# A change to a kernel

A Trainium2 kernel in raw Bass for eight cores. Each change is traced through the code before it is run; then its result is given, and at the end why.

## The inputs

From the reference program:

~~~python
kernel_name = 'mk_flamingo_gated_d1_seqx_r8_2c33f2'
~~~

The reference program's inputs, by name, type and shape, before any split over the cores:

~~~text
x: float32 [128, 64, 128]
ctx_1024: float32 [128, 64, 128]
mask_BxS2_ff1: float32 [128, 64]
g_xattn: float32 [1]
g_ffn: float32 [1]
L0_xattn_wq: float32 [128, 128]
L0_xattn_bq: float32 [128]
L0_xattn_wk: float32 [128, 128]
L0_xattn_bk: float32 [128]
L0_xattn_wv: float32 [128, 128]
L0_xattn_bv: float32 [128]
L0_ffn_gate_w: float32 [16, 128]
L0_ffn_expert_bias: float32 [16]
L0_ffn_w1: float32 [16, 128, 128]
L0_ffn_w2: float32 [16, 128, 128]
L0_ffn_w3: float32 [16, 128, 128]
L0_ffn_sw1: float32 [128, 128]
L0_ffn_sw2: float32 [128, 128]
L0_ffn_sw3: float32 [128, 128]
~~~

## The kernel

This version passes the check below. Parts that the changes do not touch are left out, as marked.

~~~python
from contextlib import ExitStack
import numpy as np
import concourse.bass as bass
from concourse import mybir
F32 = mybir.dt.float32
F32R = mybir.dt.float32r
F16 = mybir.dt.float16
U32 = mybir.dt.uint32
ALU = mybir.AluOpType
ACT = mybir.ActivationFunctionType
AX_X = mybir.AxisListType.X
CORES = 8
BATCH_ALL, SEQ, DIM = 128, 64, 128
HEADS, DH = 16, 8
EXPERTS, TOP_K = 16, 4
BATCH = BATCH_ALL // CORES
TOKENS = BATCH * SEQ
TILES = TOKENS // 128
QT = 256
QB, QTILES = QT // SEQ, QT // 128
QUARTERS = TOKENS // QT
PROJ = ((0, 1), (1, 2), (2, 4))
CHUNKS = ((0, 2), (2, 4))
GROUPS, GH = 4, 4
PAIRS = HEADS // 2
TERMS = 3
SROWS = TERMS * 32 + 2
KROWS = SROWS + 2
VCOLS = 2 * DH + 1
STEPS = EXPERTS + 1
RING = 4
GATE_GROUPS = ((0, 1), (1, 3), (3, 7), (7, 11), (11, EXPERTS))
WARM = 7
SHIFT = 16.0
SHIFT_PAIR = float(np.full(2, SHIFT, np.float16).view(np.float32)[0])
SCALE = float(1.0 / np.sqrt(DH))
EPS = 1e-5
NEVER = 1e30
PIECES = ((0, 3), (3, 8), (8, 13), (13, STEPS))
PACK_A = {"wk3": GROUPS * 96, "bk3": GROUPS, "ident": 128}
PACK_B = {"wq3": GROUPS * 96, "wv": DIM, "bq3": GROUPS, "head": GH, "tanh_in": 2, "bv": DIM, "ebias": EXPERTS,
          "ids": EXPERTS, "gateT": EXPERTS, "wq": DIM, "wk": DIM, "bq": 1, "bk": 1}
def attend(q, fill):
    def ahead(step, quarter, *batches):
        if quarter >= QUARTERS:
            return []
        return [(step, quarter * QB + b) for b in batches] if batches else [(step, quarter)]
    n = 2 * QTILES * q
    early = q > 0
    third = ahead("scores", q + 1, 2) + ahead("max", q + 1, 2)
    fourth = ahead("scores", q + 1, 3) + ahead("max", q + 1, 3)
    slots = [[("st", n), ("st", n + 1)],
             [("st", n + 2)] + ahead("scores", q + 1, 0, 1) if q == 1 else third + [("st", n + 2)],
             ([("st", n + 3)] + third + fourth if q == 1 else fourth + [("st", n + 3)]) + ahead("neg", q + 1) + [("pv", n)],
             ahead("maxT", q + 1) + (ahead("diag", q + 2) if early else []),
             [("pv", n + 1), ("norm", 2 * q)],
             [("pv", n + 2)] + (ahead("scores", q + 2, 0) if early else []),
             [("pv", n + 3)] + (ahead("scores", q + 2, 1) if early else ahead("diag", q + 2)) +
             ([("norm", 2 * q + 1)] if q + 1 < QUARTERS else []),
             ahead("max", q + 2, 0, 1)]
    if q == 0:
        slots[2:4] = [fourth + [("st", n + 3)] + ahead("neg", q + 1), ahead("maxT", q + 1) + [("pv", n)]]
    if q == CHUNKS[0][1]:
        slots[1:4] = [third + fourth + ahead("neg", q + 1), [("st", n + 2)] + ahead("maxT", q + 1) + [("st", n + 3)], [("pv", n)]]
        slots[5:] = []
    return [step for i, slot in enumerate(slots) for step in slot + fill.get(i, [])]
def schedule():
    s = [("ln1_stats", 0), ("ln1_scale", 0), ("k_fast", 0), ("xT", 0), ("ln1_stats", 1), ("q_fast", 0), ("diag", 0)]
    s += [("q_slow", 1), ("k_slow", 1), ("q_rest", 1), ("k_rest", 1), ("q_stack", 1), ("k_stack", 1), ("scores", 0)]
    s += [("scores", 1), ("w_high", 0), ("max", 0), ("max", 1), ("scores", 2), ("scores", 3)]
    s += [("w_high", 1), ("w_high", 2), ("k_slow", 2), ("max", 2), ("max", 3)]
    s += [("neg", 0), ("maxT", 0), ("w_rest", 0), ("ln1_scale", 1), ("k_rest", 2), ("small", 0), ("v", 0), ("v_sum", 0), ("xT", 1)]
    s += [("q_slow", 2), ("v_split", 0), ("diag", 1), ("q_rest", 2)]
    s += attend(0, {0: [("scores", 4), ("scores", 5), ("max", 4), ("max", 5)],
                    3: [("q_stack", 2), ("k_stack", 2), ("v", 1), ("v_sum", 1)], 5: [("v_split", 1)], 6: [("w2_load", 0), ("w_rest", 1)]})
    s += attend(1, {0: [("w_rest", 2)], 2: [("v", 2)], 3: [("v_sum", 2), ("w2_high", 0), ("v_split", 2), ("ln2_stats", 0), ("w2_high", 1),
                                       ("w2_high", 2)]})
    s += attend(2, {1: [("ln2_stats", 1), ("w2_rest", 0), ("w2_rest", 1), ("w2_rest", 2)],
                    2: [("ln2_scale", 0), ("ln2_scale", 1)],
                    3: [("x2T", 0), ("x2T", 1), ("x2_rest", 0), ("x2_rest", 1)]})
    s += attend(3, {0: [("logits", 0)] + [("router", 0, part) for part in range(6)], 1: [("pv", 10), ("pv", 11)],
                    2: [("w_high", 3), ("gexp", 0), ("silu_table", 0), ("up", 0, 0), ("router", 0, 6), ("router", 0, 7)],
                    3: [("norm", 5), ("up", 0, 1), ("gateT", 0)], 5: [("up", 1, 0)]})
    table = {(0, 0): [("w_rest", 3)], (0, 1): [("w2_high", 3), ("norm", TILES - 1), ("ln2_stats", 2)],
             (0, 2): [("ln2_scale", 2), ("ln2_stats", 3)], (0, 3): [("ln2_scale", 3), ("w2_rest", 3)],
             (0, 4): [("x2T", 2)], (0, 5): [("x2_rest", 2), ("x2T", 3)], (0, 6): [("x2_rest", 3)],
             (0, 8): [("logits", 1), ("router", 1, 0), ("router", 1, 1)], (0, 9): [("router", 1, 2), ("router", 1, 3)],
             (0, 10): [("router", 1, 4)], (0, 11): [("router", 1, 5)],
             (0, 12): [("gexp", 1), ("router", 1, 6), ("router", 1, 7)], (0, 15): [("gateT", 1)],
             (1, 4): [("y", 0)], (1, 6): [("out", 0)]}
    for c in range(len(CHUNKS)):
        for step in range(STEPS):
            s += table.get((c, step), []) + [("ffn", c, step)]
    return s + [("downs", 1), ("y", 1), ("out", 1)]
def after(eng, sem, count):
    if count > 0:
        eng.wait_ge(sem, count)
def build(nc, x, ctxT, mask, pack_a, pack_b, w1T, w2T, w3T, out):
    with ExitStack() as ctx:
        def sb(name, shape, dt=F32):
            return ctx.enter_context(nc.sbuf_tensor(name, shape, dt))
        def sem(name):
            return ctx.enter_context(nc.semaphore(name))
        def sems(name, n):
            return [sem(f"{name}{i}") for i in range(n)]
        x_t = x.rearrange("b s d -> (b s) d").rearrange("(t p) d -> p t d", p=128)
        out_t = out.rearrange("b s d -> (b s) d").rearrange("(t p) d -> p t d", p=128)
        mask_scr = nc.dram_tensor("mask_scr", [2, TOKENS], F16, kind="Internal").ap()
        q_scr, k_scr = (nc.dram_tensor(n, [128, 2, TOKENS], F16, kind="Internal").ap() for n in ("q_scr", "k_scr"))
        gate_scr = nc.dram_tensor("gate_scr", [EXPERTS, TOKENS], F32, kind="Internal").ap()
        pack_a_s, pack_b_s = sb("pack_a_s", list(pack_a.shape)), sb("pack_b_s", list(pack_b.shape))
        const = {}
        for pack, widths in ((pack_a_s, PACK_A), (pack_b_s, PACK_B)):
            at = 0
            for name, width in widths.items():
                const[name] = pack[:, at:at + width]
                at += width
        wk3, bk3, ident = (const[n] for n in PACK_A)
        wq3, wv, bq3, head, tanh_in, bv, ebias, ids, gateT, wq, wk, bq, bk = (const[n] for n in PACK_B)
        id16 = sb("id16", [128, 128], F16)
        tanh_s, bv_s = sb("tanh_s", [128, 2]), sb("bv_s", [128, DIM])
        mask_s = sb("mask_s", [BATCH, SEQ])
        mask_h, mask_l = sb("mask_h", [BATCH, SEQ], F16), sb("mask_l", [BATCH, SEQ], F16)
# ... lines 124 to 129 left out
        att, x2, out_s = x1, xn, x_s
# ... lines 131 to 133 left out
        ctx_s, xnT = sb("ctx_s", [128, TOKENS]), sb("xnT", [128, TOKENS])
        LATE = TOKENS - QT * PROJ[0][1]
# ... lines 136 to 149 left out
        lg, biased, chosen, masked, shifted, gexp, gate = (
            sb(n, [128, TILES, EXPERTS]) for n in ("lg", "biased", "chosen", "masked", "shifted", "gexp", "gate"))
        top8, top8_at = sb("top8", [128, TILES, 8]), sb("top8_at", [128, TILES, 8], U32)
        top_at = sb("top_at", [128, TILES, 8])
        hit = sb("hit", [128, TOP_K, TILES, EXPERTS])
        top, gsum, ginv = (sb(n, [128, TILES]) for n in ("top", "gsum", "ginv"))
        gateTr = xnT[0:EXPERTS, :]
        CH = QT * max(b - a for a, b in CHUNKS)
        gated_hid = prob[2:4]
        silu, hid = ([m[:, 2 * i:2 * i + 2, :].rearrange("p r n -> p (r n)").bitcast(F32) for i in range(2)]
                          for m in (probs_l, probs_h))
        u_h, u_l = ([sb(f"{n}{i}", [128, CH], F32R) for i in range(3)] for n in ("u_h", "u_l"))
        gate_b = sb("gate_b", [128, EXPERTS, CH])
        STAGED = 3 * STEPS * 128
        staged = gate_b.rearrange("p e t -> p (e t)")[:, EXPERTS * CH - STAGED:]
        w1_in, w3_in, w2_in = (staged[:, i * STEPS * 128:(i + 1) * STEPS * 128].rearrange("p (e i) -> p e i", i=128)
                               for i in range(3))
        yT = v_s.rearrange("p t d -> p (t d)")[:, 0:CH]
        bank = [ctx.enter_context(nc.psum_tensor(f"bank{i}", [128, 512], F32)) for i in range(8)]
        H1, H3, Y, O, W, M = (0, 1), (2, 4), (3, 5), 4, (5, 6), 7
        K_BANKS = (0, 1, 2, 3)
        Q_BANKS = (4, 5, 6, 0)
        KEY_BANKS = (None, 7, 4)
        V_BANKS = (3, 2, 2)
        X2_BANKS = (2, 7, 5, 6)
        OUT_BANKS = (6, 7)
        def out_bank(t):
            return Y[0] if t % 2 else O
        d_pack_a, d_pack_b, d_mask, d_mask_scr, d_mask_k = (
            sem(n) for n in ("d_pack_a", "d_pack_b", "d_mask", "d_mask_scr", "d_mask_k"))
        d_x, d_ctx, d_out = sems("d_x", len(CHUNKS)), sems("d_ctx", len(PROJ)), sem("d_out")
        d_w1, d_w3, d_w2 = sems("d_w1_", len(PIECES)), sems("d_w3_", len(PIECES)), sem("d_w2")
        d_q_scr, d_q, d_k_scr, d_k = sem("d_q_scr"), sem("d_q"), sem("d_k_scr"), sem("d_k")
        d_max, d_scr = sems("d_max", QUARTERS), sem("d_scr")
        d_gate = sems("d_gate", len(GATE_GROUPS))
        c_tanh, c_mask, c_id16, c_gate, c_bv = (
            sem(f"c_{n}") for n in ("tanh", "mask", "id16", "gate", "bv"))
        z_stack, z_v, z_ones = sem("z_stack"), sem("z_v"), sem("z_ones")
        w_hi, w_lo, w2_hi, w2_lo = (sem(n) for n in ("w_hi", "w_lo", "w2_hi", "w2_lo"))
        ln_stats, ln_mv, ln_ve, ln_rs, ln_neg, ln_shift, ln1_xn, ln2_x2 = (
# ... lines 190 to 192 left out
        k3_mm, k3_hi, k3_lo, q3_mm, q3_hi, q3_lo = (
            sem(n) for n in ("k3_mm", "k3_hi", "k3_lo", "q3_mm", "q3_hi", "q3_lo"))
        q_mm, q_hi, q_lo, k_mm, k_hi, k_lo = (sem(n) for n in ("q_mm", "q_hi", "q_lo", "k_mm", "k_hi", "k_lo"))
# ... lines 196 to 199 left out
            sem(f"a_{n}") for n in ("st_mm", "p_exp", "p_lo", "pv_mm", "o_inv", "o_norm", "x1_add"))
        x2_t, x2_hi, x2_lo, lg_mm, r_chain, r_exp, g_done, g_t, g_c = (
            sem(f"r_{n}") for n in ("x2_t", "x2_hi", "x2_lo", "lg_mm", "chain", "exp", "done", "g_t", "g_c"))
        h1_mm, h3_mm, f_silu, f_hid, f_gated, f_uh, f_ul, w2_mm = (
            sem(f"f_{n}") for n in ("h1_mm", "h3_mm", "silu", "hid", "gated", "uh", "ul", "w2_mm"))
        y_c, y_t, y_out = sem("t_y_c"), sem("t_y_t"), sem("t_y_out")
        STACK = TERMS * 16
        LAST = STEPS * len(CHUNKS) - 1
        ROUTER, ROUTER_EXP = 13, 11
        def tiles(part):
            return range(part[0] * QTILES, part[1] * QTILES)
        def tile_slice(part):
            return slice(part[0] * QTILES, part[1] * QTILES)
        def cols(part):
            return slice(part[0] * QT, part[1] * QT)
        def width(part):
            return QT * (part[1] - part[0])
        def late(part):
            return slice(cols(part).start - width(PROJ[0]), cols(part).stop - width(PROJ[0]))
        def proj_of(q):
            return next(i for i, (a, b) in enumerate(PROJ) if a <= q < b)
        def chunk_of(q):
            return next(i for i, (a, b) in enumerate(CHUNKS) if a <= q < b)
        def expert(f):
            c, s = divmod(f, STEPS)
            return s - 1 if c == 0 else (s + 1) % STEPS - 1
        def gated_ready(eng, f):
            if expert(f) < 0:
                eng.wait_ge(f_hid, f + 1)
            else:
                eng.wait_ge(f_gated, gated(f + 1))
        def probs_done(eng, f):
            if f < 2:
                eng.wait_ge(pv_mm, 2 * TILES - RING + 2 * f + 2)
                eng.wait_ge(p_lo, 2 * TILES - 1 + f)
        def gated(f):
            return sum(expert(i) >= 0 for i in range(f))
        def v_view(m, t, b):
            return m[64 * b:64 * b + 64, t, :, b * VCOLS:b * VCOLS + 2 * DH]
        def v_rows(t, b):
            return v_s[64 * b:64 * b + 64, t, :].rearrange("p t (a d) -> p t a d", a=PAIRS)
        def half_tiles(c, half):
            a = CHUNKS[c][0] * QTILES + half * QTILES
            return slice(a, a + QTILES)
        def diag_slot(q):
            return slice(q % 2 * QB, q % 2 * QB + QB)
        def stack_batches(q):
            return q_stack[0:SROWS, :, q * QT:(q + 1) * QT].rearrange("r g (b n) -> r b g n", n=SEQ)
        def spread_maxima(eng, q):
            eng.wait_ge(m_c, q + 1)
            eng.dma_start(
                q_diag[SROWS:KROWS, diag_slot(q), :, :, :].rearrange("h b g (a j) s -> h (b g a) (j s)", j=2),
                maxT_s[:, q, :]).then_inc(d_max[q], 16)
        block = ctx.enter_context(nc.Block())
        @block.sync
        def _(sp):
            def load_x(i):
                sp.dma_start(x_s[:, tile_slice(CHUNKS[i]), :], x_t[:, tile_slice(CHUNKS[i]), :]).then_inc(d_x[i], 16)
            def load_ctx(i):
                sp.dma_start(ctx_s[:, cols(PROJ[i])], ctxT[:, cols(PROJ[i])]).then_inc(d_ctx[i], 16)
            def load_weights(n):
                a, b = PIECES[n]
                for w_in, w, landed in ((w1_in, w1T, d_w1[n]), (w3_in, w3T, d_w3[n])):
                    sp.dma_start(w_in[:, a:b, :], w.rearrange("p (e i) -> p e i", i=128)[:, a:b, :]).then_inc(landed, 16)
# ... lines 264 to 280 left out
            for step, n, *more in schedule():
# ... lines 282 to 286 left out
                if step in ("q_stack", "k_stack"):
# ... lines 288 to 292 left out
                    for r, part in enumerate(terms):
                        sp.dma_start(stack[32 * r:32 * r + 32, :, at],
                                     scr[:, part, at].rearrange("(g p) n -> p g n", p=32)).then_inc(landed, 16)
                if step == "maxT" and n > 1:
                    spread_maxima(sp, n)
                if step == "w2_load":
                    sp.wait_ge(d_max[1], 16)
                    sp.dma_start(w2_in[:, :, :], w2T.rearrange("p (e i) -> p e i", i=128)).then_inc(d_w2, 16)
                if step == "gateT":
                    at = cols(CHUNKS[n])
                    sp.wait_ge(g_c, n + 1)
                    sp.dma_start(gate_scr[:, at], gateTr[:, at]).then_inc(d_scr, 16)
                    sp.wait_ge(d_scr, 16 * (n + 1))
                    for experts, landed in zip(GATE_GROUPS, d_gate):
                        group = slice(*experts)
                        if n == 0 and group.stop * CH > EXPERTS * CH - STAGED:
                            sp.wait_ge(w_lo, 2 * len(PIECES))
                            if group.stop * CH > EXPERTS * CH - STAGED // 3:
                                sp.wait_ge(w2_lo, len(PIECES))
                        if n > 0:
                            sp.wait_ge(f_gated, EXPERTS * (n - 1) + group.stop)
                        sp.dma_start(gate_b[:, group, :], gate_scr[group, at].partition_broadcast(128)).then_inc(landed, 16)
                if step == "out":
                    for half in range(2):
                        at = half_tiles(n, half)
                        sp.wait_ge(y_out, 2 * n + half + 1)
                        sp.dma_start(out_t[:, at, :], out_s[:, at, :]).then_inc(d_out, 16)
            sp.wait_ge(d_out, 2 * 16 * len(CHUNKS))
        @block.tensor
        def _(pe):
            frees = {}
            def take(i, semaphore, count):
                if i in frees:
                    pe.wait_ge(*frees[i])
                frees[i] = (semaphore, count)
                return bank[i]
            def down(f):
                c, s = divmod(f, STEPS)
                w = expert(f) + 1
                if s == 0:
                    take(Y[c], y_c, 2 * c + 2)
                if c == 0 and w in [a for a, _ in PIECES]:
                    pe.wait_ge(w2_lo, [a for a, _ in PIECES].index(w) + 1)
                pe.wait_ge(f_uh, f + 1)
                pe.matmul(bank[Y[c]][:, 0:CH], w2_h[:, w, :], u_h[f % 3][:, :], start=(s == 0), stop=False)
                pe.matmul(bank[Y[c]][:, 0:CH], w2_l[:, w, :], u_h[f % 3][:, :], start=False, stop=False)
                pe.wait_ge(f_ul, f + 1)
                pe.matmul(bank[Y[c]][:, 0:CH], w2_h[:, w, :], u_l[f % 3][:, :], start=False,
                          stop=(s == STEPS - 1)).then_inc(w2_mm, 1)
            taken = []
            def up(f, which):
                c, w = f // STEPS, expert(f) + 1
                at = cols(CHUNKS[c])
                if which == 0:
                    pe.wait_ge(x2_lo, CHUNKS[c][1])
                    if c == 0 and w in [a for a, _ in PIECES]:
                        pe.wait_ge(w_lo, 2 * [a for a, _ in PIECES].index(w) + 2)
                    dst, hi, lo, done = take(H1[f % 2], f_silu, f + 1), w1_h, w1_l, h1_mm
                else:
                    dst, hi, lo, done = take(H3[f % 2], f_hid, f + 1), w3_h, w3_l, h3_mm
                pe.matmul(dst[:, :], hi[:, w, :], x2_h[:, at], start=True, stop=False)
                pe.matmul(dst[:, :], lo[:, w, :], x2_h[:, at], start=False, stop=False)
                pe.matmul(dst[:, :], hi[:, w, :], x2_l[:, at], start=False, stop=True).then_inc(done, 1)
            pe.wait_ge(z_v, 1)
            for _ in range(WARM):
                pe.matmul(bank[M][:, :], v_l[:, 0, 0:4, :].rearrange("p a c -> p (a c)")[:, 0:128],
                          v_l.rearrange("p t a c -> p (t a c)")[:, 0:512], start=True, stop=True)
            for step, n, *more in schedule():
# ... lines 361 to 457 left out
                    last.then_inc(lg_mm, 1)
                if step == "gateT":
                    pe.wait_ge(g_done, n + 1)
                    dst = take(M, g_c, n + 1)
                    for i, t in enumerate(tiles(CHUNKS[n])):
                        last = pe.transpose(dst[0:EXPERTS, i * 128:(i + 1) * 128], gate[:, t, :], ident)
                    last.then_inc(g_t, 1)
                if step == "ffn":
                    s, = more
# ... lines 467 to 470 left out
                        down(f - 3)
                    if (f, 1) not in taken:
                        up(f, 1)
                if step == "up":
                    up(n, more[0])
                    taken.append((n, more[0]))
                if step == "downs":
                    for f in range(LAST - 3, LAST + 1):
                        down(f)
                if step == "out":
                    for half, i in enumerate(OUT_BANKS):
                        pe.wait_ge(y_c, 2 * n + half + 1)
                        dst = take(i, y_out, 2 * n + half + 1)
                        for j in range(QTILES):
                            t = half * QTILES + j
                            last = pe.transpose(dst[:, j * 128:(j + 1) * 128], yT[:, t * 128:(t + 1) * 128], ident)
                        last.then_inc(y_t, 1)
        @block.scalar
        def _(act):
# ... lines 490 to 493 left out
            def round_u(f):
                gated_ready(act, f)
                after(act, w2_mm, f - 2)
                act.activation(u_h[f % 3][:, :], gated_hid[f % 2][:, :], ACT.Copy).then_inc(f_uh, 1)
            for step, n, *more in schedule():
# ... lines 499 to 514 left out
                if step == "q_fast":
                    act.wait_ge(d_pack_b, 16)
                    for g in range(GROUPS):
                        act.wait_ge(q3_mm, g + 1)
                        act.activation(q_stack[0:96, g, cols(PROJ[0])], bank[Q_BANKS[g]][0:96, 0:width(PROJ[0])],
                                       ACT.Identity, bias=bq3[0:96, g:g + 1]).then_inc(q3_hi, 1)
                    act.activation(tanh_s[:, :], tanh_in, ACT.Tanh).then_inc(c_tanh, 1)
                if step == "w_high":
                    at = slice(*PIECES[n])
                    for w_in, hi, landed in ((w1_in, w1_h, d_w1[n]), (w3_in, w3_h, d_w3[n])):
                        act.wait_ge(landed, 16)
                        act.activation(hi[:, at, :], w_in[:, at, :], ACT.Copy).then_inc(w_hi, 1)
                if step == "w2_high":
                    at = slice(*PIECES[n])
# ... lines 529 to 554 left out
                if step == "x2T":
                    act.wait_ge(x2_t, n + 1)
                    act.activation(x2_h[:, n * QT:(n + 1) * QT], bank[X2_BANKS[n]][:, 0:QT], ACT.Copy).then_inc(x2_hi, 1)
                if step == "gexp":
                    at = tile_slice(CHUNKS[n])
                    act.wait_ge(r_chain, ROUTER * n + ROUTER_EXP)
                    act.activation(gexp[:, at, :], shifted[:, at, :], ACT.Silu if n else ACT.Exp).then_inc(r_exp, 1)
                if step == "gateT":
                    act.wait_ge(g_t, n + 1)
                    act.wait_ge(q3_lo, GROUPS)
                    act.wait_ge(q_mm, len(PROJ) - 1)
                    act.activation(gateTr[:, cols(CHUNKS[n])], bank[M][0:EXPERTS, 0:CH], ACT.Copy).then_inc(g_c, 1)
                if step == "ffn":
                    f = STEPS * n + more[0]
                    probs_done(act, f)
                    act.wait_ge(h1_mm, f + 1)
                    after(act, f_hid, f - 1)
                    act.activation(silu[f % 2][:, :], bank[H1[f % 2]][:, :], ACT.Silu).then_inc(f_silu, 1)
                    if f > 0:
                        round_u(f - 1)
# ... lines 575 to 587 left out
        def _(dve):
# ... lines 589 to 604 left out
            def normalise(part):
                dve.wait_ge(ln_rs, n_ln[0])
                for t in tiles(part):
                    last = dve.tensor_scalar(xn[:, t, :], x_s[:, t, :], mv[:, 0, t, 0:1], rs[:, 0, t:t + 1],
                                             ALU.subtract, ALU.mult)
                last.then_inc(ln1_xn, 1)
            n_chain = [0]
            def router(c, part):
                ts, nt = tile_slice(CHUNKS[c]), len(tiles(CHUNKS[c]))
                def link(ins):
                    ins.then_inc(r_chain, 1)
                    n_chain[0] += 1
                    dve.wait_ge(r_chain, n_chain[0])
                def over_tokens(a):
                    return a.unsqueeze(1).to_broadcast([128, nt, EXPERTS])
                def over_experts(a):
                    return a.unsqueeze(2).to_broadcast([128, nt, EXPERTS])
# ... lines 622 to 658 left out
                elif part == 7:
                    link(dve.tensor_reduce(gsum[:, ts], gexp[:, ts, :], AX_X, ALU.add))
                    link(dve.reciprocal(ginv[:, ts], gsum[:, ts]))
                    dve.tensor_tensor(gate[:, ts, :], gexp[:, ts, :], over_experts(ginv[:, ts]), ALU.mult).then_inc(g_done, 1)
            def rest_u(f):
                dve.wait_ge(f_uh, f + 1)
                dve.tensor_tensor(u_l[f % 3][:, :], gated_hid[f % 2][:, :], u_h[f % 3][:, :].bitcast(F32),
                                  ALU.subtract).then_inc(f_ul, 1)
            for step, n, *more in schedule():
                if step == "k_fast":
                    dve.wait_ge(d_mask, 16)
                    dve.tensor_scalar(mask_s[:, :], mask_s[:, :], -1.0, 10000.0 / SCALE / SHIFT, ALU.add,
                                      ALU.mult).then_inc(c_mask, 1)
                    dve.wait_ge(c_mask, 1)
                    dve.tensor_copy(mask_h[:, :], mask_s[:, :]).then_inc(c_mask, 1)
                    dve.wait_ge(c_mask, 2)
                    dve.tensor_tensor(mask_l[:, :], mask_s[:, :], mask_h[:, :], ALU.subtract).then_inc(c_mask, 1)
# ... lines 676 to 772 left out
                if step == "ffn":
                    s, = more
                    f = STEPS * n + s
                    probs_done(dve, f)
                    dve.wait_ge(h3_mm, f + 1)
                    dve.wait_ge(f_silu, f + 1)
                    if expert(f) < 0:
                        after(dve, f_ul, f - 1)
                        dst = gated_hid[f % 2]
                    else:
                        after(dve, f_gated, gated(f - 1))
                        dst = hid[f % 2]
                    dve.tensor_tensor(dst[:, :], silu[f % 2][:, :], bank[H3[f % 2]][:, :], ALU.mult).then_inc(f_hid, 1)
                    if f > 0:
                        rest_u(f - 1)
                if step == "downs":
                    rest_u(LAST)
                if step == "out":
                    for half, i in enumerate(OUT_BANKS):
                        at = half_tiles(n, half)
                        dve.wait_ge(y_t, 2 * n + half + 1)
                        dve.tensor_tensor(out_s[:, at, :], bank[i][:, 0:QT].rearrange("p (t d) -> p t d", d=DIM),
                                          x1[:, at, :], ALU.add).then_inc(y_out, 1)
        @block.gpsimd
        def _(pool):
            for m in (v_l, v_h):
                pool.memset(m.rearrange("p t a c -> p (t a c)").bitcast(F32), 0.0).then_inc(z_v, 1)
            pool.memset(mhalf[:, :], -0.5).then_inc(z_half, 1)
            pool.wait_ge(z_half, 1)
            for i, m in enumerate((q_stack, k_stack)):
                pool.memset(m[TERMS * 32:KROWS, :, :].rearrange("r g t -> r (g t)").bitcast(F32),
                            SHIFT_PAIR).then_inc(z_stack, 1)
                pool.wait_ge(z_stack, i + 1)
            n_ln = [0]
            def inverse_deviation(which, part):
                ts = tile_slice(part)
                n_ln[0] += 1
                pool.wait_ge(ln_ve, n_ln[0])
                pool.tensor_tensor(rs[:, which, ts], ve[:, which, ts], mhalf[:, 0:len(tiles(part))],
                                   ALU.pow).then_inc(ln_rs, 1)
            for step, n, *more in schedule():
                if step == "ln1_stats":
                    inverse_deviation(0, CHUNKS[n])
                if step == "ln2_stats":
                    inverse_deviation(1, (n, n + 1))
                    ts = tile_slice((n, n + 1))
                    pool.wait_ge(ln_rs, n_ln[0])
                    pool.wait_ge(ln_neg, n + 1)
                    pool.tensor_tensor(shift[:, ts], neg_mean[:, ts], rs[:, 1, ts], ALU.mult).then_inc(ln_shift, 1)
                if step == "xT" and n == 0:
                    pool.wait_ge(d_pack_a, 16)
                    pool.tensor_copy(id16[:, :], ident).then_inc(c_id16, 1)
                if step == "v_split":
                    at = tile_slice(PROJ[n])
                    pool.wait_ge(v_hi, n + 1)
                    for b in range(2):
                        pool.tensor_tensor(v_view(v_l, at, b), v_rows(at, b), v_view(v_h, at, b),
                                           ALU.subtract).then_inc(v_lo, 1)
                        pool.wait_ge(v_lo, 2 * n + b + 1)
                if step == "w_rest":
                    at = slice(*PIECES[n])
                    for i, (w_in, hi, lo) in enumerate(((w1_in, w1_h, w1_l), (w3_in, w3_h, w3_l))):
                        pool.wait_ge(w_hi, 2 * n + i + 1)
                        pool.tensor_tensor(lo[:, at, :], w_in[:, at, :], hi[:, at, :].bitcast(F32),
                                           ALU.subtract).then_inc(w_lo, 1)
                if step == "st":
                    pool.wait_ge(p_exp, n + 1)
                    after(pool, pv_mm, n + 1 - RING)
                    pool.tensor_tensor(prob_l[n % RING][:, :], prob[n % RING][:, :], prob_h[n % RING][:, :],
                                       ALU.subtract).then_inc(p_lo, 1)
                if step == "norm":
                    pool.wait_ge(o_norm, n + 1)
                    pool.tensor_tensor(x1[:, n, :], x_s[:, n, :], att[:, n, :], ALU.add).then_inc(x1_add, 1)
                if step == "ffn" and expert(STEPS * n + more[0]) >= 0:
                    f = STEPS * n + more[0]
                    e = expert(f)
                    for experts, landed in zip(GATE_GROUPS, d_gate):
                        if e == experts[0]:
                            pool.wait_ge(landed, 16 * (n + 1))
                    probs_done(pool, f)
                    pool.wait_ge(f_hid, f + 1)
                    after(pool, f_ul, f - 1)
                    pool.tensor_tensor(gated_hid[f % 2][:, :], hid[f % 2][:, :], gate_b[:, e, :], ALU.mult).then_inc(f_gated, 1)
def kernel(x, ctx_1024, mask_BxS2_ff1, g_xattn, g_ffn, L0_xattn_wq, L0_xattn_bq, L0_xattn_wk, L0_xattn_bk,
           L0_xattn_wv, L0_xattn_bv, L0_ffn_gate_w, L0_ffn_expert_bias, L0_ffn_w1, L0_ffn_w2, L0_ffn_w3,
           L0_ffn_sw1, L0_ffn_sw2, L0_ffn_sw3):
    import concourse.bacc as bacc
    from concourse.bass_utils import run_bass_kernel_spmd
    def turned(w, shared_w):
        w = np.concatenate([np.asarray(shared_w)[None], np.asarray(w)], 0)
        return w.transpose(2, 0, 1).reshape(w.shape[2], -1)
    def threefold(a):
        a = np.asarray(a).reshape(-1, GROUPS, 1, 32)
        return np.broadcast_to(a, (a.shape[0], GROUPS, TERMS, 32)).reshape(a.shape[0], -1)
    def spread(a):
        a = np.asarray(a).reshape(1, -1)
        return np.broadcast_to(a, (128, a.shape[1]))
    def padded(a):
        return np.concatenate([a, np.zeros((128 - a.shape[0], a.shape[1]), np.float32)], 0)
    rows = np.arange(SROWS)
    head_rows = np.where(rows[:, None] < 32 * TERMS, rows[:, None] % 32 // DH == np.arange(GH), True)
    parts = {
        "ident": np.eye(128, dtype=np.float32),
        "wk3": threefold(np.asarray(L0_xattn_wk).T), "wq3": threefold(np.asarray(L0_xattn_wq).T),
        "bk3": padded(threefold(np.asarray(L0_xattn_bk)[None]).reshape(GROUPS, -1).T),
        "bq3": padded(threefold(np.asarray(L0_xattn_bq)[None]).reshape(GROUPS, -1).T),
        "wq": np.asarray(L0_xattn_wq).T, "wk": np.asarray(L0_xattn_wk).T, "wv": np.asarray(L0_xattn_wv).T,
        "bq": np.asarray(L0_xattn_bq).reshape(DIM, 1), "bk": np.asarray(L0_xattn_bk).reshape(DIM, 1),
        "bv": spread(L0_xattn_bv), "ebias": spread(L0_ffn_expert_bias),
        "tanh_in": np.concatenate([spread(g_xattn), spread(g_ffn)], 1),
        "head": padded(head_rows.astype(np.float32)), "ids": spread(np.arange(EXPERTS, dtype=np.float32)),
        "gateT": np.asarray(L0_ffn_gate_w).T,
    }
    shared = {
        "pack_a": np.concatenate([parts[n] for n in PACK_A], 1),
        "pack_b": np.concatenate([parts[n] for n in PACK_B], 1),
        "w1T": turned(L0_ffn_w1, L0_ffn_sw1), "w2T": turned(L0_ffn_w2, L0_ffn_sw2),
        "w3T": turned(L0_ffn_w3, L0_ffn_sw3),
    }
    x, ctx_1024, mask = (np.asarray(a) for a in (x, ctx_1024, mask_BxS2_ff1))
    feeds = []
    for c in range(CORES):
        mine = slice(c * BATCH, (c + 1) * BATCH)
        own = {"x": x[mine], "ctxT": ctx_1024[mine].reshape(TOKENS, DIM).T, "mask": mask[mine]}
        feeds.append({name: np.ascontiguousarray(a) for name, a in {**own, **shared}.items()})
    nc = bacc.Bacc("TRN2", target_bir_lowering=False, num_devices=1)
    args = {name: nc.dram_tensor(f"in_{name}", a.shape, mybir.dt.from_np(a.dtype), kind="ExternalInput").ap()
            for name, a in feeds[0].items()}
    out = nc.dram_tensor("out_dram", (BATCH, SEQ, DIM), F32, kind="ExternalOutput").ap()
    build(nc, out=out, **args)
    arrays = [{f"in_{name}": a for name, a in f.items()} for f in feeds]
    r = run_bass_kernel_spmd(nc, arrays, core_ids=list(range(CORES)))
    return np.concatenate([r.results[c]["out_dram"] for c in range(CORES)], axis=0)
~~~

## The check

Each version is built for the chip and then run in the instruction-level simulator with its race detector on. The run must end, and the outputs must be finite and agree with the reference within bounds. A version can fail by a data race, a semaphore race, a deadlock, NaN or inf, wrong values, a read of memory that it has not written, or a refusal by the build. The simulator fills memory that was never written with NaN and refuses most reads of bytes that still belong to an earlier tile.

## Change 1, to the kernel above

~~~diff
--- before.py
+++ after.py
@@ -5,6 +5,7 @@
 F32 = mybir.dt.float32
 F32R = mybir.dt.float32r
 F16 = mybir.dt.float16
+BF16 = mybir.dt.bfloat16
 U32 = mybir.dt.uint32
 ALU = mybir.AluOpType
 ACT = mybir.ActivationFunctionType
@@ -29,7 +30,7 @@
 VCOLS = 2 * DH + 1
 STEPS = EXPERTS + 1
 RING = 4
-GATE_GROUPS = ((0, 1), (1, 3), (3, 7), (7, 11), (11, EXPERTS))
+GROWS = 3 * EXPERTS
 WARM = 7
 SHIFT = 16.0
 SHIFT_PAIR = float(np.full(2, SHIFT, np.float16).view(np.float32)[0])
@@ -39,7 +40,7 @@
 PIECES = ((0, 3), (3, 8), (8, 13), (13, STEPS))
 PACK_A = {"wk3": GROUPS * 96, "bk3": GROUPS, "ident": 128}
 PACK_B = {"wq3": GROUPS * 96, "wv": DIM, "bq3": GROUPS, "head": GH, "tanh_in": 2, "bv": DIM, "ebias": EXPERTS,
-          "ids": EXPERTS, "gateT": EXPERTS, "wq": DIM, "wk": DIM, "bq": 1, "bk": 1}
+          "ids": EXPERTS, "pick": EXPERTS, "gateT": EXPERTS, "wq": DIM, "wk": DIM, "bq": 1, "bk": 1}
 def attend(q, fill):
     def ahead(step, quarter, *batches):
         if quarter >= QUARTERS:
@@ -107,7 +108,6 @@
         out_t = out.rearrange("b s d -> (b s) d").rearrange("(t p) d -> p t d", p=128)
         mask_scr = nc.dram_tensor("mask_scr", [2, TOKENS], F16, kind="Internal").ap()
         q_scr, k_scr = (nc.dram_tensor(n, [128, 2, TOKENS], F16, kind="Internal").ap() for n in ("q_scr", "k_scr"))
-        gate_scr = nc.dram_tensor("gate_scr", [EXPERTS, TOKENS], F32, kind="Internal").ap()
         pack_a_s, pack_b_s = sb("pack_a_s", list(pack_a.shape)), sb("pack_b_s", list(pack_b.shape))
         const = {}
         for pack, widths in ((pack_a_s, PACK_A), (pack_b_s, PACK_B)):
@@ -116,8 +116,8 @@
                 const[name] = pack[:, at:at + width]
                 at += width
         wk3, bk3, ident = (const[n] for n in PACK_A)
-        wq3, wv, bq3, head, tanh_in, bv, ebias, ids, gateT, wq, wk, bq, bk = (const[n] for n in PACK_B)
-        id16 = sb("id16", [128, 128], F16)
+        wq3, wv, bq3, head, tanh_in, bv, ebias, ids, pick, gateT, wq, wk, bq, bk = (const[n] for n in PACK_B)
+        id16, idb = sb("id16", [128, 128], F16), sb("idb", [128, 128], BF16)
         tanh_s, bv_s = sb("tanh_s", [128, 2]), sb("bv_s", [128, DIM])
         mask_s = sb("mask_s", [BATCH, SEQ])
         mask_h, mask_l = sb("mask_h", [BATCH, SEQ], F16), sb("mask_l", [BATCH, SEQ], F16)
@@ -153,17 +153,15 @@
         top_at = sb("top_at", [128, TILES, 8])
         hit = sb("hit", [128, TOP_K, TILES, EXPERTS])
         top, gsum, ginv = (sb(n, [128, TILES]) for n in ("top", "gsum", "ginv"))
-        gateTr = xnT[0:EXPERTS, :]
+        gate3 = sb("gate3", [128, TILES, 3, EXPERTS], BF16)
+        gate3T = sb("gate3T", [GROWS, TOKENS], BF16)
+        rows_of = sb("rows_of", [GROWS, EXPERTS, 128], BF16)
         CH = QT * max(b - a for a, b in CHUNKS)
         gated_hid = prob[2:4]
         silu, hid = ([m[:, 2 * i:2 * i + 2, :].rearrange("p r n -> p (r n)").bitcast(F32) for i in range(2)]
                           for m in (probs_l, probs_h))
         u_h, u_l = ([sb(f"{n}{i}", [128, CH], F32R) for i in range(3)] for n in ("u_h", "u_l"))
-        gate_b = sb("gate_b", [128, EXPERTS, CH])
-        STAGED = 3 * STEPS * 128
-        staged = gate_b.rearrange("p e t -> p (e t)")[:, EXPERTS * CH - STAGED:]
-        w1_in, w3_in, w2_in = (staged[:, i * STEPS * 128:(i + 1) * STEPS * 128].rearrange("p (e i) -> p e i", i=128)
-                               for i in range(3))
+        w1_in, w3_in, w2_in = (sb(n, [128, STEPS, 128]) for n in ("w1_in", "w3_in", "w2_in"))
         yT = v_s.rearrange("p t d -> p (t d)")[:, 0:CH]
         bank = [ctx.enter_context(nc.psum_tensor(f"bank{i}", [128, 512], F32)) for i in range(8)]
         H1, H3, Y, O, W, M = (0, 1), (2, 4), (3, 5), 4, (5, 6), 7
@@ -171,8 +169,9 @@
         Q_BANKS = (4, 5, 6, 0)
         KEY_BANKS = (None, 7, 4)
         V_BANKS = (3, 2, 2)
-        X2_BANKS = (2, 7, 5, 6)
-        OUT_BANKS = (6, 7)
+        X2_BANKS = (2, 7, 7, 7)
+        G_BANKS = ((6, 5), (6, 3))
+        OUT_BANKS = ((7, 7), (0, 1))
         def out_bank(t):
             return Y[0] if t % 2 else O
         d_pack_a, d_pack_b, d_mask, d_mask_scr, d_mask_k = (
@@ -180,10 +179,9 @@
         d_x, d_ctx, d_out = sems("d_x", len(CHUNKS)), sems("d_ctx", len(PROJ)), sem("d_out")
         d_w1, d_w3, d_w2 = sems("d_w1_", len(PIECES)), sems("d_w3_", len(PIECES)), sem("d_w2")
         d_q_scr, d_q, d_k_scr, d_k = sem("d_q_scr"), sem("d_q"), sem("d_k_scr"), sem("d_k")
-        d_max, d_scr = sems("d_max", QUARTERS), sem("d_scr")
-        d_gate = sems("d_gate", len(GATE_GROUPS))
-        c_tanh, c_mask, c_id16, c_gate, c_bv = (
-            sem(f"c_{n}") for n in ("tanh", "mask", "id16", "gate", "bv"))
+        d_max = sems("d_max", QUARTERS)
+        c_tanh, c_mask, c_id16, c_idb, c_rows, c_gate, c_bv = (
+            sem(f"c_{n}") for n in ("tanh", "mask", "id16", "idb", "rows", "gate", "bv"))
         z_stack, z_v, z_ones = sem("z_stack"), sem("z_v"), sem("z_ones")
         w_hi, w_lo, w2_hi, w2_lo = (sem(n) for n in ("w_hi", "w_lo", "w2_hi", "w2_lo"))
         ln_stats, ln_mv, ln_ve, ln_rs, ln_neg, ln_shift, ln1_xn, ln2_x2 = (
@@ -200,12 +198,12 @@
             sem(f"a_{n}") for n in ("st_mm", "p_exp", "p_lo", "pv_mm", "o_inv", "o_norm", "x1_add"))
         x2_t, x2_hi, x2_lo, lg_mm, r_chain, r_exp, g_done, g_t, g_c = (
             sem(f"r_{n}") for n in ("x2_t", "x2_hi", "x2_lo", "lg_mm", "chain", "exp", "done", "g_t", "g_c"))
-        h1_mm, h3_mm, f_silu, f_hid, f_gated, f_uh, f_ul, w2_mm = (
-            sem(f"f_{n}") for n in ("h1_mm", "h3_mm", "silu", "hid", "gated", "uh", "ul", "w2_mm"))
+        h1_mm, h3_mm, g_mm, f_silu, f_hid, f_gated, f_uh, f_ul, w2_mm = (
+            sem(f"f_{n}") for n in ("h1_mm", "h3_mm", "g_mm", "silu", "hid", "gated", "uh", "ul", "w2_mm"))
         y_c, y_t, y_out = sem("t_y_c"), sem("t_y_t"), sem("t_y_out")
         STACK = TERMS * 16
         LAST = STEPS * len(CHUNKS) - 1
-        ROUTER, ROUTER_EXP = 13, 11
+        ROUTER, ROUTER_EXP = 17, 11
         def tiles(part):
             return range(part[0] * QTILES, part[1] * QTILES)
         def tile_slice(part):
@@ -298,20 +296,6 @@
                 if step == "w2_load":
                     sp.wait_ge(d_max[1], 16)
                     sp.dma_start(w2_in[:, :, :], w2T.rearrange("p (e i) -> p e i", i=128)).then_inc(d_w2, 16)
-                if step == "gateT":
-                    at = cols(CHUNKS[n])
-                    sp.wait_ge(g_c, n + 1)
-                    sp.dma_start(gate_scr[:, at], gateTr[:, at]).then_inc(d_scr, 16)
-                    sp.wait_ge(d_scr, 16 * (n + 1))
-                    for experts, landed in zip(GATE_GROUPS, d_gate):
-                        group = slice(*experts)
-                        if n == 0 and group.stop * CH > EXPERTS * CH - STAGED:
-                            sp.wait_ge(w_lo, 2 * len(PIECES))
-                            if group.stop * CH > EXPERTS * CH - STAGED // 3:
-                                sp.wait_ge(w2_lo, len(PIECES))
-                        if n > 0:
-                            sp.wait_ge(f_gated, EXPERTS * (n - 1) + group.stop)
-                        sp.dma_start(gate_b[:, group, :], gate_scr[group, at].partition_broadcast(128)).then_inc(landed, 16)
                 if step == "out":
                     for half in range(2):
                         at = half_tiles(n, half)
@@ -353,6 +337,14 @@
                 pe.matmul(dst[:, :], hi[:, w, :], x2_h[:, at], start=True, stop=False)
                 pe.matmul(dst[:, :], lo[:, w, :], x2_h[:, at], start=False, stop=False)
                 pe.matmul(dst[:, :], hi[:, w, :], x2_l[:, at], start=False, stop=True).then_inc(done, 1)
+            def gate_rows(f):
+                c, e = f // STEPS, expert(f)
+                if e < 0:
+                    return
+                pe.wait_ge(g_c, c + 1)
+                pe.wait_ge(c_rows, 1)
+                dst = take(G_BANKS[c][e % 2], f_gated, gated(f + 1))
+                pe.matmul(dst[:, :], rows_of[:, e, :], gate3T[:, cols(CHUNKS[c])], start=True, stop=True).then_inc(g_mm, 1)
             pe.wait_ge(z_v, 1)
             for _ in range(WARM):
                 pe.matmul(bank[M][:, :], v_l[:, 0, 0:4, :].rearrange("p a c -> p (a c)")[:, 0:128],
@@ -458,9 +450,11 @@
                     last.then_inc(lg_mm, 1)
                 if step == "gateT":
                     pe.wait_ge(g_done, n + 1)
+                    pe.wait_ge(c_idb, 1)
                     dst = take(M, g_c, n + 1)
                     for i, t in enumerate(tiles(CHUNKS[n])):
-                        last = pe.transpose(dst[0:EXPERTS, i * 128:(i + 1) * 128], gate[:, t, :], ident)
+                        last = pe.transpose(dst[0:GROWS, :].bitcast(BF16)[:, i * 128:(i + 1) * 128],
+                                            gate3[:, t, :, :].rearrange("p r e -> p (r e)"), idb[:, :])
                     last.then_inc(g_t, 1)
                 if step == "ffn":
                     s, = more
@@ -471,6 +465,7 @@
                         down(f - 3)
                     if (f, 1) not in taken:
                         up(f, 1)
+                    gate_rows(f)
                 if step == "up":
                     up(n, more[0])
                     taken.append((n, more[0]))
@@ -478,12 +473,13 @@
                     for f in range(LAST - 3, LAST + 1):
                         down(f)
                 if step == "out":
-                    for half, i in enumerate(OUT_BANKS):
+                    for half, i in enumerate(OUT_BANKS[n]):
                         pe.wait_ge(y_c, 2 * n + half + 1)
-                        dst = take(i, y_out, 2 * n + half + 1)
+                        if half == 0 or i != OUT_BANKS[n][0]:
+                            take(i, y_out, 2 * n + 2)
                         for j in range(QTILES):
                             t = half * QTILES + j
-                            last = pe.transpose(dst[:, j * 128:(j + 1) * 128], yT[:, t * 128:(t + 1) * 128], ident)
+                            last = pe.transpose(bank[i][:, t * 128:(t + 1) * 128], yT[:, t * 128:(t + 1) * 128], ident)
                         last.then_inc(y_t, 1)
         @block.scalar
         def _(act):
@@ -519,6 +515,8 @@
                         act.activation(q_stack[0:96, g, cols(PROJ[0])], bank[Q_BANKS[g]][0:96, 0:width(PROJ[0])],
                                        ACT.Identity, bias=bq3[0:96, g:g + 1]).then_inc(q3_hi, 1)
                     act.activation(tanh_s[:, :], tanh_in, ACT.Tanh).then_inc(c_tanh, 1)
+                    act.activation(rows_of[:, :, :], pick[0:GROWS, :].unsqueeze(2).to_broadcast([GROWS, EXPERTS, 128]),
+                                   ACT.Copy).then_inc(c_rows, 1)
                 if step == "w_high":
                     at = slice(*PIECES[n])
                     for w_in, hi, landed in ((w1_in, w1_h, d_w1[n]), (w3_in, w3_h, d_w3[n])):
@@ -561,9 +559,8 @@
                     act.activation(gexp[:, at, :], shifted[:, at, :], ACT.Silu if n else ACT.Exp).then_inc(r_exp, 1)
                 if step == "gateT":
                     act.wait_ge(g_t, n + 1)
-                    act.wait_ge(q3_lo, GROUPS)
-                    act.wait_ge(q_mm, len(PROJ) - 1)
-                    act.activation(gateTr[:, cols(CHUNKS[n])], bank[M][0:EXPERTS, 0:CH], ACT.Copy).then_inc(g_c, 1)
+                    act.activation(gate3T[:, cols(CHUNKS[n])], bank[M][0:GROWS, :].bitcast(BF16)[:, 0:CH],
+                                   ACT.Copy).then_inc(g_c, 1)
                 if step == "ffn":
                     f = STEPS * n + more[0]
                     probs_done(act, f)
@@ -659,11 +656,14 @@
                 elif part == 7:
                     link(dve.tensor_reduce(gsum[:, ts], gexp[:, ts, :], AX_X, ALU.add))
                     link(dve.reciprocal(ginv[:, ts], gsum[:, ts]))
-                    dve.tensor_tensor(gate[:, ts, :], gexp[:, ts, :], over_experts(ginv[:, ts]), ALU.mult).then_inc(g_done, 1)
-            def rest_u(f):
-                dve.wait_ge(f_uh, f + 1)
-                dve.tensor_tensor(u_l[f % 3][:, :], gated_hid[f % 2][:, :], u_h[f % 3][:, :].bitcast(F32),
-                                  ALU.subtract).then_inc(f_ul, 1)
+                    link(dve.tensor_tensor(gate[:, ts, :], gexp[:, ts, :], over_experts(ginv[:, ts]), ALU.mult))
+                    for r in range(2):
+                        link(dve.tensor_copy(gate3[:, ts, r, :], gate[:, ts, :]))
+                        left = dve.tensor_tensor(gate[:, ts, :] if r == 0 else gate3[:, ts, 2, :],
+                                                 gate[:, ts, :], gate3[:, ts, r, :], ALU.subtract)
+                        if r == 0:
+                            link(left)
+                    left.then_inc(g_done, 1)
             for step, n, *more in schedule():
                 if step == "k_fast":
                     dve.wait_ge(d_mask, 16)
@@ -778,20 +778,22 @@
                     dve.wait_ge(f_silu, f + 1)
                     if expert(f) < 0:
                         after(dve, f_ul, f - 1)
-                        dst = gated_hid[f % 2]
+                        dve.tensor_tensor(gated_hid[f % 2][:, :], silu[f % 2][:, :], bank[H3[f % 2]][:, :],
+                                          ALU.mult).then_inc(f_hid, 1)
                     else:
-                        after(dve, f_gated, gated(f - 1))
-                        dst = hid[f % 2]
-                    dve.tensor_tensor(dst[:, :], silu[f % 2][:, :], bank[H3[f % 2]][:, :], ALU.mult).then_inc(f_hid, 1)
-                    if f > 0:
-                        rest_u(f - 1)
-                if step == "downs":
-                    rest_u(LAST)
+                        e = expert(f)
+                        dve.tensor_tensor(hid[f % 2][:, :], silu[f % 2][:, :], bank[H3[f % 2]][:, :],
+                                          ALU.mult).then_inc(f_hid, 1)
+                        dve.wait_ge(f_hid, f + 1)
+                        dve.wait_ge(g_mm, gated(f + 1))
+                        after(dve, f_ul, f - 1)
+                        dve.tensor_tensor(gated_hid[f % 2][:, :], hid[f % 2][:, :], bank[G_BANKS[n][e % 2]][:, :],
+                                          ALU.mult).then_inc(f_gated, 1)
                 if step == "out":
-                    for half, i in enumerate(OUT_BANKS):
+                    for half, i in enumerate(OUT_BANKS[n]):
                         at = half_tiles(n, half)
                         dve.wait_ge(y_t, 2 * n + half + 1)
-                        dve.tensor_tensor(out_s[:, at, :], bank[i][:, 0:QT].rearrange("p (t d) -> p t d", d=DIM),
+                        dve.tensor_tensor(out_s[:, at, :], bank[i][:, half * QT:(half + 1) * QT].rearrange("p (t d) -> p t d", d=DIM),
                                           x1[:, at, :], ALU.add).then_inc(y_out, 1)
         @block.gpsimd
         def _(pool):
@@ -810,6 +812,11 @@
                 pool.wait_ge(ln_ve, n_ln[0])
                 pool.tensor_tensor(rs[:, which, ts], ve[:, which, ts], mhalf[:, 0:len(tiles(part))],
                                    ALU.pow).then_inc(ln_rs, 1)
+            def rest_u(f):
+                pool.wait_ge(f_uh, f + 1)
+                after(pool, w2_mm, f - 2)
+                pool.tensor_tensor(u_l[f % 3][:, :], gated_hid[f % 2][:, :], u_h[f % 3][:, :].bitcast(F32),
+                                   ALU.subtract).then_inc(f_ul, 1)
             for step, n, *more in schedule():
                 if step == "ln1_stats":
                     inverse_deviation(0, CHUNKS[n])
@@ -822,6 +829,7 @@
                 if step == "xT" and n == 0:
                     pool.wait_ge(d_pack_a, 16)
                     pool.tensor_copy(id16[:, :], ident).then_inc(c_id16, 1)
+                    pool.tensor_copy(idb[:, :], ident).then_inc(c_idb, 1)
                 if step == "v_split":
                     at = tile_slice(PROJ[n])
                     pool.wait_ge(v_hi, n + 1)
@@ -843,16 +851,10 @@
                 if step == "norm":
                     pool.wait_ge(o_norm, n + 1)
                     pool.tensor_tensor(x1[:, n, :], x_s[:, n, :], att[:, n, :], ALU.add).then_inc(x1_add, 1)
-                if step == "ffn" and expert(STEPS * n + more[0]) >= 0:
-                    f = STEPS * n + more[0]
-                    e = expert(f)
-                    for experts, landed in zip(GATE_GROUPS, d_gate):
-                        if e == experts[0]:
-                            pool.wait_ge(landed, 16 * (n + 1))
-                    probs_done(pool, f)
-                    pool.wait_ge(f_hid, f + 1)
-                    after(pool, f_ul, f - 1)
-                    pool.tensor_tensor(gated_hid[f % 2][:, :], hid[f % 2][:, :], gate_b[:, e, :], ALU.mult).then_inc(f_gated, 1)
+                if step == "ffn" and STEPS * n + more[0] > 0:
+                    rest_u(STEPS * n + more[0] - 1)
+                if step == "downs":
+                    rest_u(LAST)
 def kernel(x, ctx_1024, mask_BxS2_ff1, g_xattn, g_ffn, L0_xattn_wq, L0_xattn_bq, L0_xattn_wk, L0_xattn_bk,
            L0_xattn_wv, L0_xattn_bv, L0_ffn_gate_w, L0_ffn_expert_bias, L0_ffn_w1, L0_ffn_w2, L0_ffn_w3,
            L0_ffn_sw1, L0_ffn_sw2, L0_ffn_sw3):
@@ -881,6 +883,7 @@
         "bv": spread(L0_xattn_bv), "ebias": spread(L0_ffn_expert_bias),
         "tanh_in": np.concatenate([spread(g_xattn), spread(g_ffn)], 1),
         "head": padded(head_rows.astype(np.float32)), "ids": spread(np.arange(EXPERTS, dtype=np.float32)),
+        "pick": padded((np.arange(GROWS)[:, None] % EXPERTS == np.arange(EXPERTS)).astype(np.float32)),
         "gateT": np.asarray(L0_ffn_gate_w).T,
     }
     shared = {
~~~

### Trace

1. Hunks in order.
- BF16 is added. `GATE_GROUPS` goes and `GROWS` = 48 comes. `PACK_B` gains `pick` (16 columns).
- `gate_scr` and `gateTr` go. New buffers are `idb`, `gate3` [128,8,3,16], `gate3T` [48,1024] and `rows_of` [48,16,128], all bf16.
- `gate_b` goes, and `w1_in`, `w3_in`, `w2_in` become tensors of their own.
- `X2_BANKS` becomes (2,7,7,7), `G_BANKS` ((6,5),(6,3)), `OUT_BANKS` ((7,7),(0,1)).
- `d_scr`, `d_gate` go; `c_idb`, `c_rows`, `g_mm` come; `ROUTER` becomes 17.
- SP: the gate DMAs go. PE: `gate_rows(f)` ends each ffn step, `gateT` becomes a bf16 transpose, and `out` shares banks.
- ACT: fills `rows_of`; `gateT` copies 48 rows to `gate3T`.
- DVE: splits the gate into three bf16 parts and does the gate multiply from PSUM; `rest_u` moves to Pool. Host: `pick`.

2. SBUF space. Removed: 16·512·4 = 32768 bytes per partition. Added: 3·17·128·4 = 26112, `gate3` 768, `gate3T` 2048, `rows_of` 4096, `idb` 256, `pick` 64, in all 33344. Growth is 576 bytes; the total cannot be formed because declarations are left out.

3. Router count. Part 7 had two links. It now links the multiply, two copies and the first subtract, so six. 13 + 4 = 17 matches `ROUTER`. The last subtract gives `g_done` instead of a link, and each earlier result is waited for before its reader. The router's other parts are left out.

4. Is each new operand legal and written first? `idb` is a Pool copy, SBUF to SBUF, and PE waits `c_idb` 1. `rows_of` comes from `pick` in pack B; ACT waits `d_pack_b` before it, and PE waits `c_rows` 1. The transpose has bf16 input, identity and output view. The Trainium skill says that transposes write the input dtype uncast, and 512 contiguous bf16 columns form whole 4-byte words. ACT may read bf16 from PSUM. The `gate_rows` output is 512 fp32 columns, one bank. The DVE multiply has one PSUM input. These hold.

5. Do the Pool/DVE exchanges leave a hazard?
- `u_l[f % 3]`: its former user is `down(f-3)`, finished at `w2_mm` = f-2, and Pool now waits `after(pool, w2_mm, f - 2)`.
- `gated_hid[f % 2]`: DVE waits `f_ul` f-1, so `rest_u(f-2)` has ended, and that had waited `f_uh` f-1, so ACT's read has ended too.
- `hid` is now written and read by DVE alone, with a wait `f_hid` f+1 before the read.
- Pool's `probs_done` is gone, but for f < 2 DVE still runs it before writing the same slots. Pool reads after `f_uh`, which follows that write. Closed by these waits.

6. X2 banks. Order of x2T and gateT on bank 7 in the schedule: x2T 1, gateT 0 at attend(3), x2T 2 at (0,4), x2_rest 2 then x2T 3 at (0,5), gateT 1 at (0,15). The x2T code on PE is left out, so its `take` count cannot be read. The order itself puts `x2_rest` 2 ahead of x2T 3.

7. `gate_rows` in chunk 0. f=0 has expert -1 and returns. f=1: e=0, bank 6, frees (f_gated, 1). f=2: e=1, bank 5, frees (f_gated, 2). f=3: e=2, bank 6, waits `f_gated` 1. DVE gives that in ffn 1 after `h3_mm` 2 and `g_mm` 1, both already issued. A middle trip, f=9: e=8, bank 6, waits `f_gated` 7, from f=7. At f=15 bank 6 is left with (f_gated, 15), and at f=16 bank 5 with (f_gated, 16). No block here.

8. `gate_rows` in chunk 1, banks (6,3). f=17: s=0, `expert` = (0+1)%17-1 = 0, bank 6, waits `f_gated` 15, available. f=18: s=1, e=1, bank 3. Who holds bank 3? `Y` = (3,5), and `down(0)` ran `take(Y[c], y_c, 2 * c + 2)`, so frees[3] = (y_c, 2). Among the printed takes none touches bank 3 afterwards: H1 is 0 and 1, H3 is 2 and 4, chunk 0's gates are 6 and 5. The late `norm` comes at (0,1), before `down(0)`.

9. Can `y_c` reach 2 while PE stands at `gate_rows(18)`? Bank 3 accumulates chunk 0's `down(0)` to `down(16)`, with `stop=(s == STEPS - 1)` at f=16. The printed call in an ffn step is `down(f - 3)`: ffn 18 issues at most `down(15)`, and `down(16)` belongs to ffn 19. Four lines before that call, its condition among them, are left out. The closing `downs` loop starts at `LAST-3` = 30, which fits a lag of three with ffn 33 skipped; nothing printed lets `down(16)` come earlier. So at this point `w2_mm` can reach only 16 and the group in bank 3 is unfinished.

10. Could the evacuation come anyway? ("y", 0) is scheduled at (1,4), after ffn f=20 on whatever engine runs it; its body is left out.
- DVE in ffn 18 waits `g_mm` gated(19) = 18. The increments before f=18 number 17, and the 18th is the blocked matmul itself.
- ACT in ffn 19 waits `h1_mm` 20, from `up(19, 0)`. That is not among the early ups in the schedule and stands after `gate_rows(18)` on PE.
- Pool in ffn 19 runs `rest_u(18)`, waiting `f_uh` 19. `round_u(18)` waits `f_gated` gated(19) = 18, the stuck DVE multiply.
- On each of the three, ("y", 0) therefore lies behind a wait that needs PE to advance.
PE waits for `y_c`, `y_c` waits for a later PE matmul, and no printed increment breaks the cycle.

11. Would the earlier form have had this block? There bank 3 was only Y[0], O and early scratch, and gating read `gate_b` from SBUF. The cycle comes with `G_BANKS[1][1]` = 3.

12. Remaining place: `out` for n=0 uses bank 7 for both halves. PE signals half 0 with `y_t`, then, after `y_c` 2, transposes half 1 into columns 256-511 of the same bank without a new `take`. DVE may be reading columns 0-255. The Trainium skill says that two engines on one bank and quadrant collide even at different columns. This is a possible bank conflict, but `out` 0 is at (1,6), f=23, beyond the stop at f=18.

13. Ranking. The wait at `gate_rows(18)` follows from program order and constants, so it holds on every schedule and comes before the possible conflict in `out`. The seen places before it close, apart from left-out lines. The forecast is that PE stops at chunk 1, step 1, waiting for `y_c` 2 on bank 3, and the run hangs.

Verdict before the run: it deadlocks (chance of passing: 5 in 100).

### Result

The version deadlocked.

~~~text
DeadlockException: Deadlock detected!
simulate(): machine quiescent with 7 timeline(s) still parked — deadlock:
  Core 0: PE waits for ACT, ACT waits for PE.
  Core 0: PE is stuck at I-1137 (Matmult, kernel.py:347): t_y_c (Sem202) is 0 and must be >= 2. ACT I-1751 (Activation, kernel.py:583) would add 1, but comes 9 instructions after I-1737, where ACT is stuck; 3 more instructions would add to it.
  Core 0: ACT is stuck at I-1737 (EventSemaphore, just before kernel.py:569): f_h1_mm (Sem193) is 19 and must be >= 20. PE I-1142 (Matmult, kernel.py:339) would add 1, but comes 4 instructions after I-1137, where PE is stuck; 14 more instructions would add to it.
  Core 0: SP is stuck at I-103 (DMACopy, kernel.py:303): t_y_out (Sem204) is 0 and must be >= 1. DVE I-2379 (TensorTensor, kernel.py:796) would add 1, but comes 18 instructions after I-2348, where DVE is stuck; 3 more instructions would add to it.
  Core 0: DVE is stuck at I-2348 (EventSemaphore, just before kernel.py:790): f_g_mm (Sem195) is 17 and must be >= 18. PE I-1137 (Matmult, kernel.py:347) would add 1, but PE is stuck at it; 14 more instructions would add to it.
  Core 0: PL is stuck at I-2640 (EventSemaphore, just before kernel.py:818): f_uh (Sem199) is 18 and must be >= 19. ACT I-1741 (Activation, kernel.py:493) would add 1, but comes 3 instructions after I-1737, where ACT is stuck; 15 more instructions would add to it.
~~~

## Trying a fix

Steps 8 to 10 found this: PE at I-1137 wants `t_y_c` 2 for bank 3, ACT is behind `f_h1_mm` 20, DVE behind `f_g_mm` 18, Pool behind `f_uh` 19. Bank 7 frees with `g_c` 2. Step 12's shared bank is split, using bank 3 after `y_c` 2.

~~~diff
--- before.py
+++ after.py
@@ -171,6 +171,6 @@
         V_BANKS = (3, 2, 2)
         X2_BANKS = (2, 7, 7, 7)
-        G_BANKS = ((6, 5), (6, 3))
-        OUT_BANKS = ((7, 7), (0, 1))
+        G_BANKS = ((6, 5), (6, 7))
+        OUT_BANKS = ((7, 3), (0, 1))
         def out_bank(t):
             return Y[0] if t % 2 else O
~~~

`gate_rows(18)` now waits for `g_c` 2, which `gate_rows(17)` has already required, so `down(16)` is reached. The new risk is bank 7 at (1,6): `out` waits for the gating of f=22, and `gate_rows(24)` waits for `y_out` 2, both ahead of it in DVE order. Bank 3 is taken after `y_c` 2. Left-out users of bank 7, or a later fault that the stop hid, remain the main doubt. Chance of passing: 77 in 100.

The patched version passed the check.

The run confirms that the two lines cure the fault; it was a simulator run, not one on a chip. The gating keeps two banks in chunk 1, and nothing of the change is given up. Its cost is coupling on bank 7: `out` 0 waits there for the gating of f=22, and `gate_rows(24)` for `y_out` 2. The `OUT_BANKS` half was not run alone, so the run does not prove the need for it.

## Why change 1 failed

The deciding rule is the code's own: PE issues in program order, and `take` makes it wait for the count that the bank's last holder left. That wait can end only if the increments needed to reach the count do not depend, through any engine, on later PE work.

Before the change no printed ffn line took bank 3 after `down(0)`, because the gating read `gate_b` in SBUF. The semaphore waits are real instructions, so a chip would hang as well.

The trace in hindsight. Steps 8 to 10 decided it. Step 10 placed ("y", 0) behind blocked waits on a left-out body; the message confirms it for ACT, whose I-1751 comes 9 instructions after its stuck wait. Step 9's lag of three rested partly on left-out lines; the message does not contradict it.

Step 12's shared bank in `out` was not reached, since the stop came first. The patched version does not have it: `OUT_BANKS[0]` is (7, 3), so the two halves use different banks. Step 6's `x2T` count stays unseen, though the patched version keeps `X2_BANKS` and passes.

Step 11 is false in one detail: it counts `O` among the uses of bank 3, but `O` is 4. Bank 3 held the odd tiles' output through `out_bank`, which returns `Y[0]` for them. The step's conclusion does not depend on this.

To carry over. When a PSUM bank gets a second use in a kernel that keeps a free count per bank, find the count its last holder left and check that the instructions giving that count do not wait, through any engine, for work issued after the new take.
